# A change to a kernel

A Trainium2 kernel in raw Bass. Each change is traced through the code before it is run; then its result is given, and at the end why.

## The inputs

From the reference program:

~~~python
kernel_name = 'mk_cond_seq_d1_seqx_r8_645b6c'
~~~

The reference program's inputs, by name, type and shape:

~~~text
x: float32 [32, 128, 128]
fside_BxSxS_0: float32 [32, 128, 128]
cond_1024: float32 [32, 128]
mask_BxS_bk0: bool [32, 128]
L0_cond_attn_norm_w: float32 [128]
L0_cond_qkv_w: float32 [384, 128]
L0_cond_qkv_b: float32 [384]
L0_cond_out_w: float32 [128, 128]
L0_cond_out_b: float32 [128]
L0_cond_film_w: float32 [256, 128]
L0_cond_film_b: float32 [256]
L0_cond_sq_norm_w: float32 [128]
L0_cond_s_norm_w: float32 [128]
L0_cond_mha_in_w: float32 [384, 128]
L0_cond_mha_in_b: float32 [384]
L0_cond_mha_out_w: float32 [128, 128]
L0_cond_mha_out_b: float32 [128]
L0_cond_gate_w: float32 [128, 256]
L0_cond_gate_b: float32 [128]
L0_cond_ffn_norm_w: float32 [128]
L0_cond_gu_w: float32 [1024, 128]
L0_cond_gu_b: float32 [1024]
L0_cond_down_w: float32 [128, 512]
L0_cond_down_b: float32 [128]
~~~

## The kernel

This version passes the check below. Parts that the changes do not touch are left out, as marked.

~~~python
import math
from contextlib import ExitStack
import concourse.bass as bass
from concourse import mybir
F32 = mybir.dt.float32
BF16 = mybir.dt.bfloat16
U8 = mybir.dt.uint8
ALU = mybir.AluOpType
ACT = mybir.ActivationFunctionType
AX = mybir.AxisListType
B, S, D = 32, 128, 128
H = 16
HD = D // H
HID = 4 * D
NG = 4
G = B // NG
T = NG * S
QH = 4
NQ = H // QH
# ... lines 20 to 24 left out
R_MAX = 96
R_END = R_MAX + PARTS
SELF, CROSS = 0, 1
MID, LATE = 1, 2
W_Q, W_K, W_V, W_OUT, W_FILM, W_CQ, W_CK, W_CV, W_MO, W_GATE, W_GU, W_DOWN = 0, 1, 2, 3, 4, 6, 7, 8, 9, 10, 12, 20
N_W = 24
P_Q, P_QX, P_K, P_KX, P_CQ, P_CK = range(6)
(C_ANW, C_SNW, C_SQW, C_FNW, C_OB, C_FB, C_MOB, C_GB, C_GUB, C_DB, C_QB, C_KB, C_CQB, C_CKB, C_QXB, C_KXB) = (
    0, 1, 2, 3, 4, 5, 7, 8, 9, 17, 18, 19, 20, 21, 22, 23)
N_C = 24
N_B_DMA = 4 + 10 + 2 * NG
N_W_DMA = 9
def wait(eng, sem, value):
    if not (isinstance(value, int) and value <= 0):
        eng.wait_ge(sem, value)
def build(nc, x, side, cond, mask, anw, qkv_w, qkv_b, out_w, out_b, film_w, film_b, sqw, snw, in_w, in_b,
          mo_w, mo_b, gate_w, gate_b, fnw, gu_w, gu_b, down_w, down_b, cos_t, sin_t, ident_t, out):
    with ExitStack() as ctx:
# ... lines 43 to 47 left out
        w_t = sb("w_t", [D, N_W, D])
        w_p = sb("w_p", [D, 6, D])
# ... lines 50 to 53 left out
        col = sb("col", [D, N_C])
# ... lines 55 to 62 left out
        ones_pad = sb("ones_pad", [S, QH, 32])
# ... lines 64 to 90 left out
        xm_t = sb("xm_t", [D, T])
# ... lines 92 to 99 left out
        v_pad = [sb(f"v_pad{p}", [S, NG * NQ, 160]) for p in (SELF, CROSS)]
# ... lines 101 to 104 left out
        probs = sb("probs", [S, 2, H * S])
        w_raw = probs[:, :, :].rearrange("s n x -> s (n x)")[:, 0:N_W * D].rearrange("o (n i) -> o n i", i=D)
        den = sb("den", [D, 2 * S])
        att = [sb(f"att{p}", [D, T]) for p in (SELF, CROSS)]
# ... lines 109 to 113 left out
        t2 = sb("t2", [D, T])
        norm3 = sb("norm3", [D, T])
        g_th = sb("g_th", [D, 2, T])
        g_u = sb("g_u", [D, 2, T])
        hid = sb("hid", [D, 4, T])
        y = sb("y", [S, NG, D])
        def bank(name):
            return ctx.enter_context(nc.psum_tensor(name, [128, 512], F32))
        ps_a = [bank("ps_a0"), bank("ps_a1")]
        ps_b = [bank("ps_b0"), bank("ps_b1")]
        ps_o = bank("ps_o")
# ... lines 125 to 130 stand in the diff
        w_turned, w_kept, w_ordered = sem("w_turned"), sem("w_kept"), sem("w_ordered")
        cond_turned, cond_kept, film_made, film_tanh, film_set = (
            sem("cond_turned"), sem("cond_kept"), sem("film_made"), sem("film_tanh"), sem("film_set"))
        mask_step, mask_stored, valid_made = sem("mask_step"), sem("mask_stored"), sem("valid_made")
        rows_set = sem("rows_set")
# ... lines 136 to 141 left out
        xm_kept, x_kept, s_kept = sem("xm_kept"), sem("x_kept"), sem("s_kept")
        prod = {n: sem(f"{n}_product") for n in (
            "q", "qx", "k", "kx", "v", "ck", "cv", "mo", "gate", "ss3", "g", "val", "down", "out", "ss2", "cq")}
        roped = {n: sem(f"{n}_roped") for n in ("q", "k")}
# ... lines 146 to 152 left out
        v_kept = [sem("v_kept"), sem("cv_kept")]
        a_done, max_done, b_done, exp_done, pv_done = (
            sem("a_done"), sem("max_done"), sem("b_done"), sem("exp_done"), sem("pv_done"))
        top_hi, top_left, top_mid, top_split = sem("top_hi"), sem("top_left"), sem("top_mid"), sem("top_split")
        top_turned = sem("top_turned")
        top_in = [sem(f"top_in{b}") for b in range(NG)]
        den_inverted, att_set = sem("den_inverted"), sem("att_set")
        t1_set, sq2_set, query_set = sem("t1_set"), sem("sq2_set"), sem("query_set")
        mean2_set, root2_set, wide_set = sem("mean2_set"), sem("root2_set"), sem("wide_set")
        r2_turned, r3_turned = sem("r2_turned"), sem("r3_turned")
        upd_set, gate_tanh, gated_set, t2_set, sq3_set, h_set = (
            sem("upd_set"), sem("gate_tanh"), sem("gated_set"), sem("t2_set"), sem("sq3_set"), sem("h_set"))
        g_acted, silu_set, hid_set, y_set, y_kept, stored = (
            sem("g_acted"), sem("silu_set"), sem("hid_set"), sem("y_set"), sem("y_kept"), sem("stored"))
        def unit(g, ph, b):
            return g * 2 * NG + ph * NG + b
# ... lines 169 to 176 left out
        def _(sp):
# ... lines 178 to 182 left out
            def load_x(g):
                wait(sp, x_squared, g * NG)
                wait(sp, x_normed, g)
                wait(sp, x_kept, g)
                sp.dma_start(x_in[:, :, :], x[bass.ds(g * NG, NG), :, :].rearrange("b t d -> t b d")
                             ).then_inc(x_loaded, 16)
            def load_side(g):
                wait(sp, s_squared, g * NG)
                wait(sp, s_normed, g)
# ... lines 192 to 194 left out
            for at, src in ((W_Q, qkv_w.rearrange("(n o) i -> o n i", o=D)), (W_OUT, out_w.unsqueeze(1)),
# ... lines 196 to 201 left out
                sp.dma_start(w_raw[:, at:at + src.shape[1], :], src).then_inc(w_loaded, 16)
            def bias_rows(tile, at, src):
                n = src.shape[0] // D
                sp.dma_start(tile[at:at + n, :], src.rearrange("(n p) -> n p", p=D)).then_inc(b_loaded, 16)
# ... lines 206 to 230 left out
            def mask_row(g, ph):
                wait(sp, b_done, NQ * (unit(g, ph, 0) - NG))
# ... lines 233 to 235 left out
            def top_rows(g, ph, b):
                sp.wait_ge(top_turned, unit(g, ph, b) + 1)
                sp.dma_start(q_st[ph][R_MAX:R_END, :, b * S:(b + 1) * S], top_t[:, b, :]).then_inc(top_in[b], 16)
            def store(g):
                sp.wait_ge(y_kept, g + 1)
# ... lines 241 to 282 left out
        def _(pool):
# ... lines 284 to 292 left out
            def norm(g, raw, ms, mean, r, scaled, to, done):
# ... lines 294 to 296 left out
                pool.tensor_tensor(to[:, :, :], raw[:, :, :], r[:, :].unsqueeze(2).to_broadcast([S, NG, D]),
                                   ALU.mult).then_inc(done, 1)
            def norm_x(g):
                wait(pool, xm_kept, NG * g)
                norm(g, x_in, x_ms, x_mean, x_r, x_scaled, x_n, x_normed)
            def norm_side(g):
                wait(pool, s_kept, g)
                norm(g, s_in, s_ms, s_mean, s_r, s_scaled, s_n, s_normed)
            def rope_sum(n, g):
                s = "qk".index(n)
                pool.wait_ge(roped[n], 2 * g + 2)
# ... lines 308 to 325 left out
            def root(g, which):
                pool.wait_ge(mean2_set, 2 * g + which)
                wait(pool, wide_set, 2 * g + which - 1)
# ... lines 329 to 348 left out
        def _(act):
            def squares_x(g):
                act.wait_ge(x_loaded, 16 * (g + 1))
                wait(act, xm_kept, NG * g)
                wait(act, x_mean, g)
                for b in range(NG):
                    act.activation(x_n[:, b, :], x_in[:, b, :], ACT.Square, accum_out=x_ss[:, b:b + 1]
                                   ).then_inc(x_squared, 1)
            def squares_side(g):
                act.wait_ge(s_loaded, 16 * (g + 1))
                wait(act, s_kept, g)
                wait(act, s_mean, g)
                for b in range(NG):
                    act.activation(s_n[:, b, :], s_in[:, b, :], ACT.Square, accum_out=s_ss[:, b:b + 1]
                                   ).then_inc(s_squared, 1)
            def keep_xm(g):
                act.wait_ge(xm_turned, g + 1)
                wait(act, prod["v"], g)
                for b in range(NG):
                    act.activation(xm_t[:, b * S:(b + 1) * S], ps_m[:, b * S:(b + 1) * S], ACT.Identity,
                                   bias=film_add[:, bass.ds(g * NG + b, 1)],
                                   scale=film_mul[:, bass.ds(g * NG + b, 1)]).then_inc(xm_kept, 1)
            def keep_x(g):
                act.wait_ge(x_turned, g + 1)
                wait(act, t1_set, g)
                act.activation(x_t[:, :], ps_m[:, :], ACT.Copy).then_inc(x_kept, 1)
            def keep_side(g):
                act.wait_ge(s_turned, g + 1)
                wait(act, prod["cv"], g)
                act.activation(s_t[:, :], ps_m[:, :], ACT.Copy, scale=col[:, C_SNW:C_SNW + 1]).then_inc(s_kept, 1)
            def keep_full(n, g, bank_of, c, other, other_n):
                act.wait_ge(prod[n], g + 1)
                wait(act, rest_set[other], other_n)
                act.activation(full[n][:, :], bank_of[:, :], ACT.Identity, bias=col[:, c:c + 1]
                               ).then_inc(full_set[n], 1)
            def keep_hi(n, g):
                act.wait_ge(full_set[n], g + 1)
                wait(act, stacked[n], 16 * PARTS * PARTS * g)
                act.activation(part[n][:, 0, :], full[n][:, :], ACT.Copy).then_inc(hi_set[n], 1)
            def keep_mid(n, g):
                act.wait_ge(rest_set[n], g + 1)
                act.activation(part[n][:, 1, :], rest[n][:, :], ACT.Copy).then_inc(mid_set[n], 1)
            def keep_top(g, ph, b):
                act.wait_ge(top_flipped, unit(g, ph, b) + 1)
                wait(act, top_in[b], 16 * (2 * g + ph))
                act.activation(top_t[:, b, :], ps_mb[0:PARTS * H, 0:S], ACT.Copy).then_inc(top_turned, 1)
            def exps(g, ph, b, q):
                n = unit(g, ph, b)
                act.wait_ge(b_done, NQ * n + q + 1)
                if q == 0:
                    wait(act, pv_done, n - 1)
                act.activation(probs[:, b % 2, q * T:(q + 1) * T], ps_b[q % 2][:, :], ACT.Exp, scale=SCALE
                               ).then_inc(exp_done, 1)
            def gate(g):
                act.wait_ge(prod["gate"], g + 1)
                wait(act, t2_set, g)
                act.activation(gate_th[:, :], ps_d[1][:, :], ACT.Tanh, scale=0.5, bias=half_gate_b[:, :]
                               ).then_inc(gate_tanh, 1)
# ... lines 407 to 415 stand in the diff
                wait(act, stored, 16 * g)
                act.activation(y[:, :, :], ps_m[:, :].rearrange("t (b d) -> t b d", b=NG), ACT.Copy
                               ).then_inc(y_kept, 1)
            def square2(g):
                act.wait_ge(t1_set, g + 1)
                wait(act, prod["cq"], g)
                act.activation(norm2[:, :], t1[:, :], ACT.Square).then_inc(sq2_set, 1)
            def square3(g):
                act.wait_ge(t2_set, g + 1)
                wait(act, prod["val"], 4 * g)
                act.activation(norm3[:, :], t2[:, :], ACT.Square).then_inc(sq3_set, 1)
            squares_x(0)
# ... lines 428 to 433 left out
            act.activation(col[:, :], ps_m[:, 128:128 + N_C], ACT.Copy).then_inc(cond_kept, 1)
            act.wait_ge(film_made, 1)
            act.wait_ge(cond_kept, 2)
            act.activation(film_th[:, :], ps_m[:, B:2 * B], ACT.Tanh, bias=col[:, C_FB:C_FB + 1]
                           ).then_inc(film_tanh, 1)
            act.wait_ge(film_set, 5)
            keep_xm(0)
            keep_x(0)
            keep_hi("q", 0)
            keep_mid("q", 0)
# ... lines 444 to 460 stand in the diff
                    exps(g, ph, 2, q)
                for q in range(NQ):
                    exps(g, ph, 3, q)
            def window(i, first, last):
                keep_side(i)
                keep_full("ck", i, ps_d[0], C_CKB, "cq", i)
                keep_hi("ck", i)
# ... lines 468 to 501 stand in the diff
            for j in range(4):
                gated_unit(G - 1, j)
            keep_y(G - 1)
        @block.tensor
        def _(pe):
            def turn(in_tile, g, ready, ready_n, done):
                pe.wait_ge(ready, ready_n)
                for b in range(NG):
                    mm = pe.transpose(ps_m[:, b * 128:(b + 1) * 128], in_tile(b), ident[:, :])
                mm.then_inc(done, 1)
            def dense(to, w, rhs, done, start=True, stop=True):
                mm = pe.matmul(to[:, :], w, rhs, start=start, stop=stop)
                if stop:
                    mm.then_inc(done, 1)
            def turn_xm(g):
                turn(lambda b: x_n[:, b, :], g, x_normed, g + 1, xm_turned)
            def turn_x(g):
                pe.wait_ge(xm_kept, NG * (g + 1))
                turn(lambda b: x_in[:, b, :], g, x_loaded, 16 * (g + 1), x_turned)
            def turn_side(g):
# ... lines 522 to 535 stand in the diff
                    mm = pe.matmul(ps_d[0][:, b * D:(b + 1) * D], src[:, b * S:(b + 1) * S], w,
                                   start=True, stop=True)
                mm.then_inc(done, 1)
            def v_product(g):
                pe.wait_ge(roped["k"], 2 * g + 1)
                values(g, xm_t, w_t[:, W_V, :], prod["v"])
            def ck_product(g):
                pe.wait_ge(s_kept, g + 1)
                pe.wait_ge(v_kept[SELF], g + 1)
                dense(ps_d[0], w_p[:, P_CK, :], s_t[:, :], prod["ck"])
            def cv_product(g):
                pe.wait_ge(full_set["ck"], g + 1)
                values(g, s_t, w_t[:, W_CV, :], prod["cv"])
            def max_scores(g, ph, b, q):
                n = unit(g, ph, b)
                name = ("q", "k") if ph == SELF else ("cq", "ck")
                if b == 0 and q == 0:
                    for one in name:
                        pe.wait_ge(stacked[one], 16 * PARTS * PARTS * (g + 1))
                    pe.wait_ge(mask_in[ph], 16 * (g + 1))
                wait(pe, max_done, NQ * n + q - 1)
                for j in range(QH):
                    h = QH * q + j
                    mm = pe.matmul(ps_a[q % 2][:, j * S:(j + 1) * S], q_st[ph][0:R_MAX, h, b * S:(b + 1) * S],
                                   k_st[ph][0:R_MAX, h, b * S:(b + 1) * S], start=True, stop=True)
                mm.then_inc(a_done, 1)
            def turn_top(g, ph, b):
                n = unit(g, ph, b)
                pe.wait_ge(top_split, n + 1)
                pe.transpose(ps_mb[:, 0:S], top_part[:, b, :], ident_b[:, :]).then_inc(top_flipped, 1)
            def prob_scores(g, ph, b, q):
                n = unit(g, ph, b)
                if q == 0:
# ... lines 569 to 593 stand in the diff
                dense(ps_d[1], w_t[:, W_MO, :], att[CROSS][:, :], prod["mo"])
            def gate_product(g):
                pe.wait_ge(upd_set, g + 1)
                dense(ps_d[1], w_t[:, W_GATE, :], t1[:, :], None, stop=False)
                dense(ps_d[1], w_t[:, W_GATE + 1, :], upd[:, :], prod["gate"], start=False)
            def token_means(g, squares, squares_set, bank_of, done):
                pe.wait_ge(squares_set, g + 1)
                for b in range(NG):
                    mm = pe.matmul(bank_of[:, b:b + 1], squares[:, b * S:(b + 1) * S], mean_w[:, :],
                                   start=True, stop=True)
                mm.then_inc(done, 1)
            def turn_factors(g, which, bank_of, done):
                pe.wait_ge(wide_set, 2 * g + which)
                for b in range(NG):
                    mm = pe.transpose(bank_of[:, b * S:(b + 1) * S], r_wide[:, b, :], ident[:, :])
                mm.then_inc(done, 1)
            def ss3_product(g):
                token_means(g, norm3, sq3_set, ps_d[0], prod["ss3"])
            def out_product(g):
                pe.wait_ge(att_set, NG * g + 2)
                pe.wait_ge(max_done, NQ * unit(g, CROSS, 0))
                dense(ps_a[0], w_t[:, W_OUT, :], att[SELF][:, :], prod["out"])
            def ss2_product(g):
                token_means(g, norm2, sq2_set, ps_a[1], prod["ss2"])
            def cq_product(g):
                pe.wait_ge(query_set, g + 1)
                dense(ps_a[0], w_p[:, P_CQ, :], norm2[:, :], prod["cq"])
            def mlp_up(g, j):
                if j == 0:
                    pe.wait_ge(h_set, g + 1)
# ... lines 624 to 630 stand in the diff
            def mlp_down(g):
# ... lines 632 to 638 stand in the diff
            pe.wait_ge(c_loaded, 16 * 5)
            for n in range(6):
                for m in range(4):
                    mm = pe.transpose((ps_a + ps_b + ps_d)[n][:, m * D:(m + 1) * D], w_raw[:, 4 * n + m, :],
                                      ident[:, :])
                mm.then_inc(w_turned, 1)
# ... lines 645 to 647 left out
            for at, rows in ((C_ANW, bias_raw), (C_QB, head_bias), (C_QXB, head_bias_x)):
                n = rows.shape[0]
                mm = pe.transpose(ps_m[:, 128 + at:128 + at + n], rows[:, :], ident[0:n, 0:n])
            mm.then_inc(cond_turned, 1)
# ... lines 652 to 659 left out
            pe.wait_ge(consts_set, 3 + QH)
            pe.wait_ge(w_ordered, 8)
            pe.wait_ge(eye_set, 2)
            turn_xm(0)
            turn_x(0)
            q_product(0)
            qx_product(0)
            k_product(0)
            kx_product(0)
            v_product(0)
            def attention_tail(g, ph, late=None):
                for q in range(NQ):
                    max_scores(g, ph, 2, q)
                    prob_scores(g, ph, 0, q)
                    if q == 1:
# ... lines 675 to 681 stand in the diff
                    prob_scores(g, ph, 1, q)
                    if q == 1:
                        pe.wait_ge(top_turned, unit(g, ph, 2))
                        turn_top(g, ph, 2)
                for q in range(NQ):
                    weigh(g, ph, 1, q)
                    prob_scores(g, ph, 2, q)
# ... lines 689 to 694 stand in the diff
                for q in range(NQ):
                    weigh(g, ph, 3, q)
            def window(i, first, last):
                max_scores(i, SELF, 0, 0)
                if first:
                    pe.wait_ge(x_kept, 1)
                else:
                    pe.wait_ge(top_turned, unit(i, SELF, 0))
# ... lines 703 to 786 stand in the diff
                mlp_up(G - 1, j)
            mlp_down(G - 1)
            pe.wait_ge(top_turned, unit(G, SELF, 0))
            turn_y(G - 1)
        @block.vector
        def _(dve):
            def means_x(g):
                dve.wait_ge(x_squared, NG * (g + 1))
                wait(dve, x_scaled, g)
                dve.tensor_scalar(x_ms[:, :], x_ss[:, :], 1.0 / D, EPS, ALU.mult, ALU.add).then_inc(x_mean, 1)
            def means_side(g):
                dve.wait_ge(s_squared, NG * (g + 1))
                wait(dve, s_scaled, g)
                dve.tensor_scalar(s_ms[:, :], s_ss[:, :], 1.0 / D, EPS, ALU.mult, ALU.add).then_inc(s_mean, 1)
            def by_batch(ap):
                return ap.rearrange("p (b t) -> p b t", b=NG)
# ... lines 803 to 809 stand in the diff
                dve.scalar_tensor_tensor(by_batch((rope_b[s] if swapped else full[n])[:, :]), by_batch(src[:, :]),
                                         col[:, c:c + 1], table, ALU.add, ALU.mult).then_inc(roped[n], 1)
            def keep_v(g, ph):
                dve.wait_ge(prod[("v", "cv")[ph]], g + 1)
                wait(dve, pv_done, unit(g, ph, 0) - NG)
                to = v_pad[ph][:, :, :].rearrange("t n (j c) -> t n j c", j=QH)[:, :, :, 0:HD]
                dve.tensor_tensor(to, ps_d[0][:, :].rearrange("t (n j d) -> t n j d", j=QH, d=HD),
                                  v_bias[ph][:, :].rearrange("t (n j d) -> t n j d", j=QH, d=HD), ALU.add
                                  ).then_inc(v_kept[ph], 1)
            def maxima(g, ph, b, q):
                n = unit(g, ph, b)
                dve.wait_ge(a_done, NQ * n + q + 1)
                dve.tensor_reduce(top[:, b, QH * q:QH * (q + 1)], ps_a[q % 2][:, :].rearrange(
                    "p (h k) -> p h k", h=QH), AX.X, ALU.max).then_inc(max_done, 1)
            def split_top(g, ph, b):
                n = unit(g, ph, b)
                parts = [top_part[:, b, p * H:(p + 1) * H] for p in range(PARTS)]
                dve.wait_ge(max_done, NQ * (n + 1))
                wait(dve, top_flipped, n - NG + 1)
                dve.tensor_scalar(parts[0], top[:, b, :], -1.0, None, ALU.mult).then_inc(top_hi, 1)
                dve.wait_ge(top_hi, n + 1)
                dve.scalar_tensor_tensor(top_rest[:, b, :], top[:, b, :], -1.0, parts[0], ALU.mult, ALU.subtract
                                         ).then_inc(top_left, 1)
                dve.wait_ge(top_left, n + 1)
                dve.tensor_copy(parts[1], top_rest[:, b, :]).then_inc(top_mid, 1)
                dve.wait_ge(top_mid, n + 1)
                dve.tensor_tensor(parts[2], top_rest[:, b, :], parts[1], ALU.subtract).then_inc(top_split, 1)
# ... lines 837 to 847 stand in the diff
                wait(dve, prod["gate"], g)
                dve.scalar_tensor_tensor(t1[:, :], ps_a[0][:, :], col[:, C_OB:C_OB + 1], x_t[:, :], ALU.add, ALU.add
                                         ).then_inc(t1_set, 1)
            def mean_of(g, which, bank_of, made):
                dve.wait_ge(made, g + 1)
                dve.tensor_scalar(ms2[:, :], bank_of[:, 0:NG], EPS, None, ALU.add).then_inc(mean2_set, 1)
            def widen(g, which):
                dve.wait_ge(root2_set, 2 * g + which)
                dve.tensor_copy(r_wide[:, :, :], r2[:, :].unsqueeze(2).to_broadcast([S, NG, D])
                                ).then_inc(wide_set, 1)
            def normed(g, t, c, bank_of, turned, to, done):
# ... lines 859 to 861 left out
            def update(g):
                dve.wait_ge(prod["mo"], g + 1)
                wait(dve, prod["gate"], g)
                keep = valid[:, bass.ds(g * NG, NG)].unsqueeze(2).to_broadcast([D, NG, S])
                dve.scalar_tensor_tensor(by_batch(upd[:, :]), by_batch(ps_d[1][:, :]), col[:, C_MOB:C_MOB + 1],
                                         keep, ALU.add, ALU.mult).then_inc(upd_set, 1)
            def residual2(g):
                dve.wait_ge(gate_tanh, g + 1)
# ... lines 870 to 872 left out
                wait(dve, y_kept, g)
                dve.scalar_tensor_tensor(t2[:, :], gate_th[:, :], 0.5, t1[:, :], ALU.mult, ALU.add
                                         ).then_inc(t2_set, 1)
            def silu_of(g, j):
                dve.wait_ge(g_acted, 4 * g + j + 1)
                dve.scalar_tensor_tensor(g_th[:, j % 2, :], g_th[:, j % 2, :], 1.0, g_u[:, j % 2, :], ALU.add, ALU.mult
                                         ).then_inc(silu_set, 1)
            def hidden(g, j):
                dve.wait_ge(silu_set, 4 * g + j + 1)
                dve.wait_ge(prod["val"], 4 * g + j + 1)
                wait(dve, prod["down"], g)
                dve.scalar_tensor_tensor(hid[:, j, :], ps_b[j % 2][:, :], col[:, C_GUB + 4 + j:C_GUB + 5 + j],
# ... lines 885 to 891 stand in the diff
            dve.memset(minus_half[:, :], -0.5).then_inc(consts_set, 1)
            dve.wait_ge(consts_set, 3)
            for j in range(QH):
                dve.memset(ones_pad[:, j, j * HD:(j + 1) * HD], 1.0).then_inc(consts_set, 1)
            for tile in v_pad:
# ... lines 897 to 905 left out
            dve.tensor_scalar(some_valid[:, :], padded[:, :], -1.0, 1.0, ALU.mult, ALU.add).then_inc(mask_step, 1)
# ... lines 907 to 925 left out
            for p, w in ((P_Q, W_Q), (P_K, W_K), (P_CQ, W_CQ), (P_CK, W_CK)):
                dve.tensor_copy(w_p[:, p, :].rearrange("i (d h) -> i d h", d=HD),
                                w_t[:, w, :].rearrange("i (h d) -> i d h", d=HD)).then_inc(w_ordered, 1)
# ... lines 929 to 936 left out
            dve.tensor_scalar(half_g_b[:, :], col[:, C_GUB:C_GUB + 4], 0.5, None, ALU.mult).then_inc(film_set, 1)
            dve.wait_ge(film_tanh, 1)
            dve.tensor_scalar(film_th[:, :], film_th[:, :], 0.1, 1.0, ALU.mult, ALU.add).then_inc(film_set, 1)
            dve.wait_ge(film_set, 2)
            dve.tensor_scalar(film_mul[:, :], film_th[:, :], col[:, C_ANW:C_ANW + 1], None, ALU.mult
                              ).then_inc(film_set, 1)
            dve.tensor_scalar(film_add[:, :], ps_m[:, 2 * B:3 * B], col[:, C_FB + 1:C_FB + 2], None, ALU.add
                              ).then_inc(film_set, 1)
            dve.tensor_copy(valid[:, :], ps_m[:, 3 * B:4 * B]).then_inc(film_set, 1)
            rope("q", 0, 0)
            rope("q", 0, 1)
            rope("k", 0, 0)
            rope("k", 0, 1)
# ... lines 950 to 1021 stand in the diff
            residual2(G - 1)
            mean_of(G - 1, LATE, ps_d[0], prod["ss3"])
            widen(G - 1, LATE)
            normed(G - 1, t2, C_FNW, ps_d[0], r3_turned, norm3, h_set)
            for j in range(4):
                silu_of(G - 1, j)
                hidden(G - 1, j)
            residual3(G - 1)
# ... lines 1030 to 1063 left out
~~~

## The check

Each version is built for the chip and then run in the instruction-level simulator with its race detector on. The run must end, and the outputs must be finite and agree with the reference within bounds. A version can fail by a data race, a semaphore race, a deadlock, NaN or inf, wrong values, a read of memory that it has not written, or a refusal by the build. The simulator fills memory that was never written with NaN and refuses most reads of bytes that still belong to an earlier tile. The race detector takes semaphore waits and drains, with what follows from them, as order. Queue order serves between TensorE's matmuls and transposes, except in the row-tile case below; on another engine it does not order a compute instruction's write after an earlier compute instruction's read, whatever the distance. It also counts as data races, when nothing orders them, two engines on one PSUM bank and 32-partition quadrant, reads included; two matmuls from different row tiles of one tiling mode into one bank and quadrant; and two Pool instructions in which different Q7 cores both read or both write the same 16 partitions, the cores being counted from each operand's start partition. A wait on an engine's compute instruction covers its earlier compute instructions. Most reads of SBUF or PSUM bytes last written under another tensor's name are refused, padding included.

## Change 1, to the kernel above

~~~diff
--- before.py
+++ after.py
@@ -125,6 +125,7 @@
         ps_d = [bank("ps_d0"), bank("ps_d1")]
         ps_m = bank("ps_m")
         ps_mb = ps_m[:, :].bitcast(BF16)
+        ps_den = ps_d[1]
         w_loaded, b_loaded, c_loaded = sem("w_loaded"), sem("b_loaded"), sem("c_loaded")
         consts_set, eye_set = sem("consts_set"), sem("eye_set")
         bias_ordered = sem("bias_ordered")
@@ -407,9 +408,9 @@
             def gated_unit(g, j):
                 act.wait_ge(prod["g"], 4 * g + j + 1)
                 wait(act, hid_set, 4 * g + max(j - 1, 0))
-                act.activation(g_th[:, j % 2, :], ps_d[(j + 1) % 2][:, :], ACT.Tanh, scale=0.5,
+                act.activation(g_th[:, j % 2, :], ps_d[j % 2][:, :], ACT.Tanh, scale=0.5,
                                bias=half_g_b[:, j:j + 1])
-                act.activation(g_u[:, j % 2, :], ps_d[(j + 1) % 2][:, :], ACT.Identity, scale=0.5,
+                act.activation(g_u[:, j % 2, :], ps_d[j % 2][:, :], ACT.Identity, scale=0.5,
                                bias=half_g_b[:, j:j + 1]).then_inc(g_acted, 1)
             def keep_y(g):
                 act.wait_ge(y_turned, g + 1)
@@ -444,17 +445,22 @@
             keep_hi("k", 0)
             keep_mid("k", 0)
             squares_side(0)
-            def attention_tail(g, ph, split=None):
+            def attention_tail(g, ph, late=None, more=False):
                 exps(g, ph, 0, 0)
                 keep_top(g, ph, 1)
+                if late is not None:
+                    square3(late)
                 for q in range(1, NQ):
                     exps(g, ph, 0, q)
                 exps(g, ph, 1, 0)
                 keep_top(g, ph, 2)
                 for q in range(1, NQ):
                     exps(g, ph, 1, q)
-                if split is not None:
-                    keep_mid("k", split)
+                if more and ph == SELF:
+                    squares_x(g + 1)
+                if more and ph == CROSS:
+                    keep_mid("k", g + 1)
+                    squares_side(g + 1)
                 exps(g, ph, 2, 0)
                 keep_top(g, ph, 3)
                 for q in range(1, NQ):
@@ -468,34 +474,32 @@
                 if not first:
                     gate(i - 1)
                 keep_top(i, SELF, 0)
-                if not first:
-                    square3(i - 1)
                 keep_mid("ck", i)
-                attention_tail(i, SELF)
-                if not last:
-                    squares_x(i + 1)
+                attention_tail(i, SELF, None if first else i - 1, not last)
+                if not first:
+                    gated_unit(i - 1, 0)
+                if not last:
+                    keep_xm(i + 1)
                 square2(i)
-                if not first:
-                    gated_unit(i - 1, 0)
+                if not last:
+                    keep_x(i + 1)
+                if not first:
                     gated_unit(i - 1, 1)
-                    gated_unit(i - 1, 2)
                 keep_full("cq", i, ps_a[0], C_CQB, "ck", i + 1)
                 keep_hi("cq", i)
+                if not first:
+                    gated_unit(i - 1, 2)
                 keep_mid("cq", i)
                 if not first:
                     gated_unit(i - 1, 3)
                     keep_y(i - 1)
                 if not last:
-                    keep_xm(i + 1)
-                    keep_x(i + 1)
+                    keep_hi("q", i + 1)
                 keep_top(i, CROSS, 0)
                 if not last:
-                    keep_hi("q", i + 1)
                     keep_mid("q", i + 1)
                     keep_hi("k", i + 1)
-                attention_tail(i, CROSS, None if last else i + 1)
-                if not last:
-                    squares_side(i + 1)
+                attention_tail(i, CROSS, None, not last)
             steps(window, act.Fori)
             gate(G - 1)
             square3(G - 1)
@@ -522,14 +526,13 @@
                 turn(lambda b: s_n[:, b, :], g, s_normed, g + 1, s_turned)
             def q_product(g):
                 pe.wait_ge(xm_kept, NG * (g + 1))
-                dense(ps_d[0], w_p[:, P_Q, :], xm_t[:, :], prod["q"])
+                dense(ps_o, w_p[:, P_Q, :], xm_t[:, :], prod["q"])
             def qx_product(g):
-                dense(ps_d[1], w_p[:, P_QX, :], xm_t[:, :], prod["qx"])
+                pe.wait_ge(roped["q"], 2 * g + 1)
+                dense(ps_o, w_p[:, P_QX, :], xm_t[:, :], prod["qx"])
             def k_product(g):
-                pe.wait_ge(roped["q"], 2 * g + 1)
                 dense(ps_d[0], w_p[:, P_K, :], xm_t[:, :], prod["k"])
             def kx_product(g):
-                pe.wait_ge(roped["q"], 2 * g + 2)
                 dense(ps_d[1], w_p[:, P_KX, :], xm_t[:, :], prod["kx"])
             def values(g, src, w, done):
                 for b in range(NG):
@@ -569,25 +572,24 @@
                     pe.wait_ge(top_in[b], 16 * (2 * g + ph + 1))
                 wait(pe, exp_done, NQ * n + q - 1)
                 for j in range(QH):
-                    h = QH * q + j
+                    h = QH * j + q
                     mm = pe.matmul(ps_b[q % 2][:, j * S:(j + 1) * S], k_st[ph][0:R_END, h, b * S:(b + 1) * S],
                                    q_st[ph][0:R_END, h, b * S:(b + 1) * S], start=True, stop=True)
                 mm.then_inc(b_done, 1)
             def weigh(g, ph, b, q):
                 n = unit(g, ph, b)
                 if q == 0:
-                    pe.wait_ge(exp_done, NQ * (n + 1))
                     pe.wait_ge(v_kept[ph], g + 1)
                     if b % 2 == 0:
-                        wait(pe, att_set, g * NG + ph * 2 + b // 2)
-                at = (b % 2) * S + (2 * S if q >= 2 else 0)
-                for j in ((0, 1), (2, 3))[q % 2]:
+                        wait(pe, att_set, g * NG + ph * 2 + b // 2 - 1)
+                pe.wait_ge(exp_done, NQ * n + q + 1)
+                for bank_of, ones in ((ps_o, False), (ps_den, True)):
                     for c in range(NQ):
-                        w = (v_pad[ph][:, b * NQ + c, j * 32:(j + 1) * 32] if q < 2 else ones_pad[:, j, :])
-                        mm = pe.matmul(ps_o[32 * c:32 * c + 32, at:at + S], w,
-                                       probs[:, b % 2, (QH * c + j) * S:(QH * c + j + 1) * S],
-                                       start=(j == 0), stop=(j == QH - 1))
-                if q == 3:
+                        w = ones_pad[:, q, :] if ones else v_pad[ph][:, b * NQ + c, q * 32:(q + 1) * 32]
+                        mm = pe.matmul(bank_of[32 * c:32 * c + 32, b * S:(b + 1) * S], w,
+                                       probs[:, b % 2, (QH * q + c) * S:(QH * q + c + 1) * S],
+                                       start=(q == 0), stop=(q == QH - 1))
+                if q == QH - 1:
                     mm.then_inc(pv_done, 1)
             def mo_product(g):
                 pe.wait_ge(att_set, NG * (g + 1))
@@ -624,7 +626,7 @@
                     pe.wait_ge(gate_tanh, g + 1)
                 if j >= 2:
                     pe.wait_ge(g_acted, 4 * g + j - 1)
-                dense(ps_d[(j + 1) % 2], w_t[:, W_GU + j, :], norm3[:, :], prod["g"])
+                dense(ps_d[j % 2], w_t[:, W_GU + j, :], norm3[:, :], prod["g"])
                 if j >= 2:
                     pe.wait_ge(hid_set, 4 * g + j - 1)
                 dense(ps_b[j % 2], w_t[:, W_GU + 4 + j, :], norm3[:, :], prod["val"])
@@ -632,7 +634,7 @@
                 pe.wait_ge(g_acted, 4 * g + 3)
                 for j in range(4):
                     pe.wait_ge(hid_set, 4 * g + j + 1)
-                    dense(ps_d[1], w_t[:, W_DOWN + j, :], hid[:, j, :], prod["down"], start=(j == 0), stop=(j == 3))
+                    dense(ps_d[0], w_t[:, W_DOWN + j, :], hid[:, j, :], prod["down"], start=(j == 0), stop=(j == 3))
             def turn_y(g):
                 turn(lambda b: t2[:, b * S:(b + 1) * S], g, y_set, g + 1, y_turned)
             pe.wait_ge(w_loaded, 16 * N_W_DMA)
@@ -675,7 +677,8 @@
                         pe.wait_ge(top_turned, unit(g, ph, 1))
                         turn_top(g, ph, 1)
                 if late is not None:
-                    turn_factors(late, LATE, ps_d[0], r3_turned)
+                    ss3_product(late)
+                    pe.wait_ge(gate_tanh, late + 1)
                 for q in range(NQ):
                     max_scores(g, ph, 3, q)
                     weigh(g, ph, 0, q)
@@ -689,6 +692,8 @@
                     if q == 1:
                         pe.wait_ge(top_turned, unit(g, ph, 3))
                         turn_top(g, ph, 3)
+                    if q == 1 and late is not None:
+                        turn_factors(late, LATE, ps_d[0], r3_turned)
                 for q in range(NQ):
                     weigh(g, ph, 2, q)
                     prob_scores(g, ph, 3, q)
@@ -703,84 +708,79 @@
                 turn_side(i)
                 max_scores(i, SELF, 0, 1)
                 ck_product(i)
+                if not first:
+                    mo_product(i - 1)
                 max_scores(i, SELF, 0, 2)
-                if not first:
-                    pe.wait_ge(roped["k"], 2 * i + 2)
-                    mo_product(i - 1)
+                cv_product(i)
                 max_scores(i, SELF, 0, 3)
-                cv_product(i)
+                if not first:
+                    gate_product(i - 1)
                 max_scores(i, SELF, 1, 0)
-                if not first:
-                    gate_product(i - 1)
-                max_scores(i, SELF, 1, 1)
                 pe.wait_ge(s_kept, i + 1)
                 turn_top(i, SELF, 0)
-                max_scores(i, SELF, 1, 2)
-                if not first:
-                    pe.wait_ge(v_kept[CROSS], i + 1)
-                    ss3_product(i - 1)
-                max_scores(i, SELF, 1, 3)
+                for q in (1, 2, 3):
+                    max_scores(i, SELF, 1, q)
+                pe.wait_ge(v_kept[CROSS], i + 1)
+                pe.wait_ge(roped["k"], 2 * i + 2)
                 attention_tail(i, SELF, None if first else i - 1)
+                if not first:
+                    mlp_up(i - 1, 0)
+                if not last:
+                    pe.wait_ge(top_turned, unit(i, CROSS, 0))
+                    turn_xm(i + 1)
                 out_product(i)
-                if not first:
-                    mlp_up(i - 1, 0)
+                if not last:
+                    q_product(i + 1)
+                    turn_x(i + 1)
                 ss2_product(i)
                 if not first:
                     mlp_up(i - 1, 1)
                 turn_factors(i, MID, ps_a[1], r2_turned)
+                if not last:
+                    qx_product(i + 1)
+                cq_product(i)
                 if not first:
                     mlp_up(i - 1, 2)
-                cq_product(i)
-                if not first:
                     mlp_up(i - 1, 3)
                     mlp_down(i - 1)
-                    pe.wait_ge(top_turned, unit(i, CROSS, 0))
+                    if last:
+                        pe.wait_ge(top_turned, unit(i, CROSS, 0))
+                    else:
+                        pe.wait_ge(x_kept, i + 2)
                     turn_y(i - 1)
                 max_scores(i, CROSS, 0, 0)
-                if not last:
-                    if first:
-                        pe.wait_ge(top_turned, unit(i, CROSS, 0))
-                    else:
-                        pe.wait_ge(y_kept, i)
-                    turn_xm(i + 1)
                 max_scores(i, CROSS, 0, 1)
                 if not last:
-                    turn_x(i + 1)
+                    if not first:
+                        pe.wait_ge(y_set, i)
+                    k_product(i + 1)
                 max_scores(i, CROSS, 0, 2)
                 if not last:
-                    if first:
-                        pe.wait_ge(v_kept[CROSS], 1)
-                    else:
+                    if not first:
                         pe.wait_ge(g_acted, 4 * i)
-                    q_product(i + 1)
+                    kx_product(i + 1)
                 max_scores(i, CROSS, 0, 3)
-                if not last:
-                    if first:
-                        pe.wait_ge(roped["k"], 2)
-                    else:
-                        pe.wait_ge(y_set, i)
-                    qx_product(i + 1)
                 max_scores(i, CROSS, 1, 0)
-                if not last:
-                    k_product(i + 1)
+                if first:
+                    pe.wait_ge(x_kept, 2)
+                else:
+                    pe.wait_ge(y_kept, i)
+                turn_top(i, CROSS, 0)
                 max_scores(i, CROSS, 1, 1)
-                if last:
-                    pe.wait_ge(y_kept, i)
+                if not last:
+                    v_product(i + 1)
+                max_scores(i, CROSS, 1, 2)
+                max_scores(i, CROSS, 1, 3)
+                if not last:
+                    pe.wait_ge(roped["q"], 2 * i + 4)
+                    pe.wait_ge(roped["k"], 2 * i + 4)
                 else:
-                    pe.wait_ge(x_kept, i + 2)
-                turn_top(i, CROSS, 0)
-                max_scores(i, CROSS, 1, 2)
-                if not last:
-                    kx_product(i + 1)
-                max_scores(i, CROSS, 1, 3)
-                if not last:
-                    v_product(i + 1)
+                    pe.wait_ge(g_acted, 4 * i)
                 attention_tail(i, CROSS)
             steps(window, pe.Fori)
-            pe.wait_ge(y_set, G - 1)
             mo_product(G - 1)
             gate_product(G - 1)
-            pe.wait_ge(g_acted, 4 * (G - 1))
+            pe.wait_ge(y_set, G - 1)
             ss3_product(G - 1)
             turn_factors(G - 1, LATE, ps_d[0], r3_turned)
             for j in range(4):
@@ -803,7 +803,7 @@
             def rope(n, g, swapped):
                 s = "qk".index(n)
                 c = {"q": (C_QB, C_QXB), "k": (C_KB, C_KXB)}[n][swapped]
-                src = ps_d[swapped]
+                src = ps_o if n == "q" else ps_d[swapped]
                 dve.wait_ge(prod[n + ("x" if swapped else "")], g + 1)
                 wait(dve, rest_set[n], g)
                 table = (cos, sin)[swapped][:, :].unsqueeze(1).to_broadcast([D, NG, S])
@@ -837,11 +837,11 @@
             def attended(g, ph, pair):
                 n = g * NG + ph * 2 + pair
                 dve.wait_ge(pv_done, 2 * n + 2)
-                dve.reciprocal(den[:, :], ps_o[:, 2 * S:4 * S]).then_inc(den_inverted, 1)
+                dve.reciprocal(den[:, :], ps_den[:, pair * 2 * S:(pair + 1) * 2 * S]).then_inc(den_inverted, 1)
                 dve.wait_ge(den_inverted, n + 1)
                 wait(dve, prod[("out", "mo")[ph]], g)
-                dve.tensor_tensor(att[ph][:, pair * 2 * S:(pair + 1) * 2 * S], ps_o[:, 0:2 * S], den[:, :],
-                                  ALU.mult).then_inc(att_set, 1)
+                dve.tensor_tensor(att[ph][:, pair * 2 * S:(pair + 1) * 2 * S],
+                                  ps_o[:, pair * 2 * S:(pair + 1) * 2 * S], den[:, :], ALU.mult).then_inc(att_set, 1)
             def residual1(g):
                 dve.wait_ge(prod["out"], g + 1)
                 dve.wait_ge(x_kept, g + 1)
@@ -885,7 +885,7 @@
                                          g_th[:, j % 2, :], ALU.add, ALU.mult).then_inc(hid_set, 1)
             def residual3(g):
                 dve.wait_ge(prod["down"], g + 1)
-                dve.scalar_tensor_tensor(t2[:, :], ps_d[1][:, :], col[:, C_DB:C_DB + 1], t2[:, :], ALU.add, ALU.add
+                dve.scalar_tensor_tensor(t2[:, :], ps_d[0][:, :], col[:, C_DB:C_DB + 1], t2[:, :], ALU.add, ALU.add
                                          ).then_inc(y_set, 1)
             dve.memset(ones_pad[:, :, :], 0.0).then_inc(consts_set, 1)
             dve.memset(mean_w[:, :], 1.0 / D).then_inc(consts_set, 1)
@@ -950,72 +950,73 @@
             dve.wait_ge(consts_set, 5 + QH)
             keep_v(0, SELF)
             means_side(0)
-            def attention_tail(g, ph, late=None):
+            def attention_tail(g, ph, late=None, more=False):
                 for q in range(NQ):
                     maxima(g, ph, 2, q)
                 split_top(g, ph, 2)
                 if late is not None:
-                    widen(late, LATE)
+                    mean_of(late, LATE, ps_d[0], prod["ss3"])
                 for q in range(NQ):
                     maxima(g, ph, 3, q)
                 split_top(g, ph, 3)
                 if late is not None:
+                    widen(late, LATE)
+                if more:
+                    (means_x, means_side)[ph](g + 1)
+                attended(g, ph, 0)
+                if late is not None:
                     normed(late, t2, C_FNW, ps_d[0], r3_turned, norm3, h_set)
-                attended(g, ph, 0)
             def window(i, first, last):
-                for q in range(NQ):
-                    maxima(i, SELF, 0, q)
+                maxima(i, SELF, 0, 0)
+                maxima(i, SELF, 0, 1)
+                if not first:
+                    update(i - 1)
+                maxima(i, SELF, 0, 2)
+                maxima(i, SELF, 0, 3)
                 split_top(i, SELF, 0)
-                if not first:
-                    update(i - 1)
+                keep_v(i, CROSS)
                 maxima(i, SELF, 1, 0)
-                keep_v(i, CROSS)
                 maxima(i, SELF, 1, 1)
                 if not first:
                     residual2(i - 1)
                 maxima(i, SELF, 1, 2)
                 maxima(i, SELF, 1, 3)
                 split_top(i, SELF, 1)
-                if not first:
-                    mean_of(i - 1, LATE, ps_d[0], prod["ss3"])
-                attention_tail(i, SELF, None if first else i - 1)
-                if not last:
-                    means_x(i + 1)
+                attention_tail(i, SELF, None if first else i - 1, not last)
                 attended(i, SELF, 1)
                 residual1(i)
-                mean_of(i, MID, ps_a[1], prod["ss2"])
                 if not first:
                     silu_of(i - 1, 0)
                     hidden(i - 1, 0)
+                mean_of(i, MID, ps_a[1], prod["ss2"])
+                if not last:
+                    rope("q", i + 1, 0)
                 widen(i, MID)
                 normed(i, t1, C_SQW, ps_a[1], r2_turned, norm2, query_set)
                 if not first:
-                    for j in (1, 2, 3):
+                    silu_of(i - 1, 1)
+                    hidden(i - 1, 1)
+                if not last:
+                    rope("q", i + 1, 1)
+                if not first:
+                    for j in (2, 3):
                         silu_of(i - 1, j)
                         hidden(i - 1, j)
                     residual3(i - 1)
                 for q in range(3):
                     maxima(i, CROSS, 0, q)
                 if not last:
-                    rope("q", i + 1, 0)
+                    rope("k", i + 1, 0)
                 maxima(i, CROSS, 0, 3)
                 split_top(i, CROSS, 0)
                 if not last:
-                    rope("q", i + 1, 1)
-                maxima(i, CROSS, 1, 0)
-                if not last:
-                    rope("k", i + 1, 0)
-                maxima(i, CROSS, 1, 1)
-                maxima(i, CROSS, 1, 2)
-                if not last:
                     rope("k", i + 1, 1)
-                maxima(i, CROSS, 1, 3)
+                for q in range(NQ):
+                    maxima(i, CROSS, 1, q)
                 split_top(i, CROSS, 1)
                 if not last:
                     keep_v(i + 1, SELF)
-                attention_tail(i, CROSS)
-                if not last:
-                    means_side(i + 1)
+                attention_tail(i, CROSS, None, not last)
                 attended(i, CROSS, 1)
             steps(window, dve.Fori)
             update(G - 1)
~~~

### Trace

1. Hunks in order.
- `ps_den = ps_d[1]` is a second name for an existing bank.
- ACT `gated_unit` now reads `ps_d[j % 2]`. ACT `attention_tail` and `window` are reordered.
- PE `q_product` and `qx_product` now write `ps_o`; the `roped["q"]` waits shift.
- `prob_scores` uses `h = QH * j + q`. `weigh` writes numerators to `ps_o` and denominators to `ps_den`, columns `b*S`, with its `exp_done` wait per q and its `att_set` wait one lower.
- `mlp_up` uses `ps_d[j % 2]`; `mlp_down` and `residual3` use `ps_d[0]`.
- PE tail and window are reordered.
- DVE `rope` reads `ps_o` for q; `attended` reads pair columns of `ps_den` and `ps_o`; DVE tail and window are reordered.

2. Do head indices still agree? `exps` puts quarter q at `probs[:, b % 2, q*T:(q+1)*T]`, with T = 512, so slot 4q+j holds head 4j+q. `weigh` reads `(QH * q + c) * S`, which is head 4c+q, and pairs it with `v_pad[..., b*NQ + c, q*32:(q+1)*32]`. `keep_v` puts head 4c+j at column 40j of 160, and slice 32j:32j+32 holds it at 8j to 8j+8. HD = 8. `ones_pad[:, q, q*8:(q+1)*8]` lines up. Example: q=1, c=2 gives head 9 on both sides.

3. Do accumulation groups survive sharing a bank? `start=(q == 0)` clears bits over the bank and quadrant c only, leaving data. Groups for one b run q=0..3 before the next b starts, in both `ps_o` and `ps_den`. Interleaved matmuls go to `ps_a`, `ps_b`, `ps_d[0]` and `ps_m`. Columns of b=0 keep their data when b=1 starts. The sums are sound.

4. q and qx in `ps_o`. In the prologue, q is written, rope q 0 reads it, and qx waits `roped["q"] >= 1`. In window i, `q_product(i+1)` follows `out_product(i)`, which waits `att_set >= 4i+2`, so both SELF reads are over. `qx_product(i+1)` waits 2i+3, the first rope of i+1. Before the CROSS tail PE waits `roped["q"] >= 2i+4`. In window 0, SELF waits `roped["k"] >= 2`, and DVE's rope q steps come before it. A wait on an engine's compute instruction covers its earlier compute instructions, so these reads are ordered.

5. `ps_den` against other users of `ps_d[1]`. SELF i>0: `pe.wait_ge(gate_tanh, late + 1)` stands before the first weigh. SELF 0: kx was read by rope k 1, covered by `roped["k"] >= 2`. CROSS, not last: `roped["k"] >= 2i+4`; last: `g_acted >= 4i`. `mlp_up(i-1, 1)` comes after `out_product`, whose wait covers the reciprocal. All of these hold.

6. `weigh` against `attended` inside one tail. The line is now `wait(pe, att_set, g * NG + ph * 2 + b // 2 - 1)` for even b. `attended(g, ph, pair)` with n = 4g+2ph+pair raises `att_set` to n+1.
- g=0, SELF, b=0: value -1, no wait. Nothing has been attended yet.
- g=0, SELF, b=2: value 0, no wait.
- g=0, CROSS, b=0: value 1; `out_product` already took 2. b=2: value 2, while CROSS pair 0 signals 3.
- g=1, SELF, b=0: value 3; `mo_product(0)` already took 4. b=2: value 4, while pair 0 signals 5.
- Last window, any b=2: again one below the pair 0 signal.

So weigh for b=2 is not held by pair 0's attention read. The columns differ: pair 0 reads 0 to 255, b=2 writes 256 to 383. The bank does not: `ps_o` is one 2 KiB bank, [128, 512] fp32, and the same for `ps_den`. `attended` reads all 128 partitions and `weigh` writes all four quadrants. The Trainium skill's PSUM page guards by bank × quadrant, not by address: disjoint columns of one bank still collide.

7. Does another path order them in window 0, SELF? DVE after `split_top(0,0,3)`: `means_x(1)`, then `attended(0,0,0)`, which waits `pv_done >= 2`. PE finishes `weigh` b=1 (pv_done 2), interleaved with `prob_scores` b=2, then issues weigh b=2, q=0. Its waits are `v_kept[SELF] >= 1` and `exp_done >= 4*2+0+1 = 9`.
- `exp_done` 9 needs ACT's unit 2, q=0, which waits `b_done >= 9` and `pv_done >= 1`.
- `b_done` 9 needs `prob_scores` unit 2, q=0, held by `top_in[2]` and `exp_done`; the top split of unit 2 precedes `attended` on DVE.
- Before it ACT runs `squares_x(1)`, waiting on `x_loaded`, `xm_kept` and `x_mean`; the first two come from load, turn and keep work, and `x_mean` 1 is from prologue-side means. None is signalled by `attended`.
- The next DVE signals PE needs, maxima and split of unit 3, also precede `attended`.

Neither the reciprocal of `ps_den` nor the multiply from `ps_o` has an outgoing edge to weigh b=2. Both start exactly when pv_done reaches 2, as PE moves on to b=2. The passing version waited 1 here, which was this edge. The finding is an unordered PE write against a DVE read in one bank and quadrant.

8. Could a hang come first? Window 0 up to there: `turn_side` after `x_kept` 1; ck after `s_kept`; `cv_product` after `full_set["ck"]`, made by ACT before `keep_top(0)`; `keep_v(0, CROSS)` after DVE's split 0; `turn_top` 0 after that split; PE's `v_kept[CROSS]` wait is met. In the tail, `turn_top` 1 waits `top_turned >= 1`, and ACT exps 0,0 then keep_top 1 match PE order. `weigh(0, q)` needs `exp_done` up to 4, all of whose scores are already issued. No cycle appears on the printed lines.

9. Remaining: `mlp_down` into `ps_d[0]` follows `g_acted >= 4g+3`, so gated unit 2's read is over. `residual3` reads the same bank. `k_product(i+1)` waits `y_set >= i` and `kx_product` waits `g_acted >= 4i`. These are guarded.

10. Ranking: the missing order between `attended` pair 0 and `weigh` b=2 is met in the first SELF tail and repeats in each phase. It needs no particular schedule, since no semaphore chain exists. No value fault or earlier hang was found. The forecast is a data race by PSUM bank conflict on `ps_o` or `ps_d[1]`.

Verdict before the run: it fails with a data race (chance of passing: 4 in 100).

### Result

The version failed with a data race.

~~~text
PsumBankConflict: PSUM bank conflict (core 0): DVE READ(ps_d1) and the earlier PE WRITE(ps_d1) both use PSUM bank 6, partitions 0-31, and nothing orders them: the earlier instruction is PE instruction #241 and engine DVE is only synchronized with PE instructions through #232.
Prior Instruction I-1840 :  PE Matmult out=[dt.float32@ps_d1_set+256:[[512, 32], [1, 128]]] in=[dt.float32@probs_set:[[4096, 128], [1, 128]], dt.float32@ones_pad_set:[[128, 128], [1, 32]]] start_tensor_calc=True stop_tensor_calc=False tile_size=(128, 32) tile_position=(0, 0) 
Current Instruction I-4910 : DVE Reciprocal wait:S[pv_done]>=2 out=[dt.float32@den_set:[[256, 128], [1, 256]]] in=[dt.float32@ps_d1_set:[[512, 128], [1, 256]]]  update:S[den_inverted]++1
~~~

## Trying a fix

Steps 6 and 7 found this fault: PE #241 is `weigh` b=2, q=0, c=0 writing `ps_d1` from column 256; DVE's `Reciprocal`, at `pv_done` >= 2, covers PE only through #232. The `- 1` in the `att_set` wait removed the needed edge; restore the count.

~~~diff
--- before.py
+++ after.py
@@ -582,5 +582,5 @@
                     pe.wait_ge(v_kept[ph], g + 1)
                     if b % 2 == 0:
-                        wait(pe, att_set, g * NG + ph * 2 + b // 2 - 1)
+                        wait(pe, att_set, g * NG + ph * 2 + b // 2)
                 pe.wait_ge(exp_done, NQ * n + q + 1)
                 for bank_of, ones in ((ps_o, False), (ps_den, True)):
~~~

`weigh` b=2 now waits for pair 0's multiply, which follows its reciprocal, so both banks are free. The edge also orders the rewrite of `den` by pair 1 after pair 0's read. A deadlock is the new risk, but pair 0 needs only `pv_done` through b=1, and `widen` and both splits precede it on DVE. Left-out Pool and SP order remains a small risk for a hidden second fault. Chance of passing: 92 in 100.

The patched version passed the check.

The pass confirms the restored wait and that nothing later in the run fails; the patched version was not run on a chip. It cures the fault by raising one wait count, and gives up the overlap of pair 0's attention read with `weigh` b=2. The forecast's "pair 0 needs only `pv_done` through b=1" is false: the multiply also waits `den_inverted` and `prod[("out", "mo")[ph]]`. The order it restores for `den` was not tested alone.

## Why change 1 failed

The rule is that two engines may not be in one PSUM bank and 32-partition quadrant without an order, even at disjoint columns; it comes from the check and from the Trainium skill's PSUM page. Before the change, the unlowered `att_set` count kept the next pair's matmuls behind the previous pair's multiply. A chip would be harmed if the accesses overlap in time: that page measures such pairs raising `PSUM_COLLISION`, with mostly wrong data read. Whether they overlap here was not run on a chip.

The trace in hindsight. Steps 6 and 7 decided it: wait value 0 against pair 0's signal of 1, in one bank, with no path through `exp_done` 9.

Step 7 is false in "Both start exactly when pv_done reaches 2": `pv_done` 2 is only a lower bound for the reciprocal, and the multiply waits for `den_inverted` 1 as well. The missing edge stands regardless.

The trace never tested `den`, whose rewrite by `attended` pair 1 had also lost its order after pair 0's multiply; no run shows that race by itself, and the restored wait orders it too. The failing run did not reach the later windows of steps 4, 5 and 9; the patched version ran through them cleanly.

To carry over. When a wait that guards a buffer is lowered or removed, check that the PSUM accesses of two engines that it ordered lie in different banks or different 32-partition quadrants, not just different columns, or are ordered by another path, and list every other reuse (here `den`) that the old wait also ordered.
